# A change to a kernel

A Trainium2 kernel in raw Bass. Each change is traced through the code before it is run; then its result is given, and at the end why.

## The inputs

The reference program's inputs, by name, type and shape:

~~~text
dense_ctx: float32 [512, 16]
ids: int32 [512, 48]
tbl_0: float32 [1000, 32]
tbl_1: float32 [12500, 32]
tbl_2: float32 [1000, 32]
tbl_3: float32 [125000, 32]
tbl_4: float32 [1000, 32]
tbl_5: float32 [125000, 32]
tbl_6: float32 [1000, 32]
tbl_7: float32 [12500, 32]
tbl_8: float32 [12500, 32]
tbl_9: float32 [1000, 32]
tbl_10: float32 [1000, 32]
tbl_11: float32 [1000, 32]
tbl_12: float32 [125000, 32]
tbl_13: float32 [125000, 32]
tbl_14: float32 [1000, 32]
tbl_15: float32 [1250, 32]
tbl_16: float32 [125000, 32]
tbl_17: float32 [12500, 32]
tbl_18: float32 [1250, 32]
tbl_19: float32 [125000, 32]
tbl_20: float32 [1000, 32]
tbl_21: float32 [1000, 32]
tbl_22: float32 [1250, 32]
tbl_23: float32 [125000, 32]
tbl_24: float32 [12500, 32]
tbl_25: float32 [1000, 32]
tbl_26: float32 [12500, 32]
tbl_27: float32 [12500, 32]
tbl_28: float32 [1000, 32]
tbl_29: float32 [1000, 32]
tbl_30: float32 [1000, 32]
tbl_31: float32 [1000, 32]
tbl_32: float32 [1250, 32]
tbl_33: float32 [1000, 32]
tbl_34: float32 [1000, 32]
tbl_35: float32 [1000, 32]
tbl_36: float32 [1250, 32]
tbl_37: float32 [1000, 32]
tbl_38: float32 [1250, 32]
tbl_39: float32 [1000, 32]
tbl_40: float32 [1250, 32]
tbl_41: float32 [1250, 32]
tbl_42: float32 [1000, 32]
tbl_43: float32 [1000, 32]
tbl_44: float32 [1000, 32]
tbl_45: float32 [1000, 32]
tbl_46: float32 [1000, 32]
tbl_47: float32 [1000, 32]
W_top1: float32 [448, 512]
b_top1: float32 [512]
W_top2: float32 [512, 256]
b_top2: float32 [256]
W_top3: float32 [256, 1]
L0_rec_W1: float32 [2304, 128]
L0_rec_b1: float32 [128]
L0_rec_W2: float32 [6144, 128]
L0_rec_b2: float32 [128]
L0_rec_W3: float32 [6144, 128]
L0_rec_b3: float32 [128]
~~~

## The kernel

This version passes the check below. Parts that the changes do not touch are left out, as marked.

~~~python
from contextlib import ExitStack
import numpy as np
import concourse.bass as bass
import concourse.mybir as mybir
ROWS = [1000, 12500, 1000, 125000, 1000, 125000, 1000, 12500, 12500, 1000, 1000, 1000, 125000, 125000,
        1000, 1250, 125000, 12500, 1250, 125000, 1000, 1000, 1250, 125000, 12500, 1000, 12500, 12500,
        1000, 1000, 1000, 1000, 1250, 1000, 1000, 1000, 1250, 1000, 1250, 1000, 1250, 1250, 1000, 1000,
        1000, 1000, 1000, 1000]
F = len(ROWS)
E = 32
B = 512
P = 128
NB = B // P
TILES = NB * E
CTX = 16
SHIFTS = F // 2 + 1
PAIRS = F * (F + 1) // 2
KT = -(-PAIRS // P)
REST = PAIRS - (KT - 1) * P
COPIES = (0, 32, 64)
STACK = COPIES[-1] + REST
assert REST <= 32
Z = KT * P
Q = 4
BANKS = F // Q
RING = 5
HID1, HID2 = 512, 256
TAKES = ("ADADADADADAD", "DADADADADADD")
A_BANKS = [[n for n in range(BANKS) if t[n] == "A"] for t in TAKES]
D_BANKS = [[n for n in range(BANKS) if t[n] == "D"] for t in TAKES]
NA = [len(a) for a in A_BANKS]
PRODS, FMAS = [Q * len(a) for a in A_BANKS], [Q * len(d) for d in D_BANKS]
CHAINS = 2
SUMS = [n + 1 for n in NA]
CHUNKS = (1, 2, 0, 3)
GATHERS, SPREAD, GROUP = 2, 8, 12
W1_SETUP = 7
SETUP = W1_SETUP + 2 * BANKS
PAIR_BANK = (1, 0, 0)
PAIRS_AT = (12, 14, 17)
LAST_USER = [max(m for m in range(BANKS) if (BANKS + m) % RING == r) for r in range(RING)]
SCALE = 4
HALF_RANGE = 2.0 ** -13
SQUARE = 2.0 ** -8
TINY = 1e-30
TINY0 = 1e-15
EXPONENT = 0x7F800000
def build(nc, ids, tables, ctx_in, select, pairs_of, w_pair, w_pair_t, w2, w3, b_cin, wt1, bt1, wt2, bt2, wt3, out):
    f32, f16, i32, u32 = mybir.dt.float32, mybir.dt.float16, mybir.dt.int32, mybir.dt.uint32
    ALU, ACT, AX = mybir.AluOpType, mybir.ActivationFunctionType, mybir.AxisListType
    with ExitStack() as stack:
        def sb(name, shape, dt=f32):
            return stack.enter_context(nc.sbuf_tensor(name, shape, dt))
        def ps(name, shape, dt=f32):
            return stack.enter_context(nc.psum_tensor(name, shape, dt))
        def sem(name):
            return stack.enter_context(nc.semaphore(name))
        def wait(eng, s, value):
            if not (isinstance(value, int) and value <= 0):
                eng.wait_ge(s, value)
# ... lines 61 to 65 left out
        prods = [work[:, 0:n0].rearrange("p (a o) -> p a o", a=NA[0]),
                 work[:, n0:n0 + n1].rearrange("p (a o) -> p a o", a=NA[1])]
        zT = work[:, n0 + n1:n0 + n1 + Z].rearrange("p (t c) -> p t c", c=P)
        w1s = sb("w1s", [P, KT, P])
        w1b = sb("w1b", [P, KT, P])
        wsq = sb("wsq", [P, KT, P])
        wst, zst = sb("wst", [P, P], f16), sb("zst", [P, P], f16)
        sel = sb("sel", [2 * F, Z], f16)
        member = sb("member", [P, KT, F])
        xs0 = sb("xs0", [P, 2, F])
        x0hl = sb("x0hl", [P, 2, P], f16)
        x0T = sb("x0T", [P, P], f16)
        mx0, sc0 = sb("mx0", [P, 2, 2]), sb("sc0", [P, 2])
# ... lines 79 to 95 left out
        part = [sb(f"part{l}", [P, Q * P]) for l in (2, 3)]
# ... lines 97 to 116 left out
        misc = [ps(f"m{n}", [P, Q * P]) for n in range(2)]
# ... lines 118 to 127 left out
        s_setup = sem("setup_done")
        s_scaled = sem("weights_scaled_in_psum")
        s_xx = sem("xx_tiles")
        s_x0 = sem("x0_scale_steps")
        s_xs0, s_x0hi, s_x0lo = sem("x0_scaled"), sem("x0_hi"), sem("x0_lo")
        s_msq = sem("layer1_unit")
        s_x0pad = sem("x0_padded")
        s_x0t = sem("x0T_ready")
        s_zt, s_zts = sem("pair_sums_in_psum"), sem("squares_saved")
        s_zst = sem("stacked_squares_ready")
        s_mpsq = sem("x0_unit_squared")
        s_l1 = sem("layer1_in_psum")
        s_m = [sem(f"merged{l}") for l in (2, 3)]
        s_pre = [sem(f"pre{l}") for l in (1, 2, 3)]
        s_relu = [sem(f"relu{l}") for l in (1, 2)]
        s_scale = [sem(f"scale{l}_steps") for l in (1, 2)]
# ... lines 144 to 147 left out
        s_prod = [sem(f"products{l}") for l in (2, 3)]
        s_fma = [sem(f"fmas{l}") for l in (2, 3)]
        s_sum = [sem(f"sums{l}") for l in (2, 3)]
        s_pool = [sem(f"pooled{l}") for l in (1, 2, 3)]
        s_xc = [sem(f"xc{l}_ready") for l in (2, 3)]
        s_tt, s_tts, s_low, s_h1p, s_h1, s_h2p, s_h2, s_yp, s_ys, s_out = (
            sem(n) for n in ("hT_in_psum", "hT_saved", "low_ready", "h1_in_psum", "h1_ready", "h2_in_psum",
                             "h2_ready", "y_in_psum", "y_saved", "y_stored"))
        def bank_done(eng, layer, tile, n):
            if n in A_BANKS[layer]:
                wait(eng, s_prod[layer], tile * PRODS[layer] + Q * (A_BANKS[layer].index(n) + 1))
            else:
                wait(eng, s_fma[layer], tile * FMAS[layer] + Q * (D_BANKS[layer].index(n) + 1))
        def steps(eng, step):
            for v in range(-4, 1):
                step(v, v % 2)
            with eng.Fori(0, (TILES - 6) // 2) as pair:
                step(pair * 2 + 1, 1)
                step(pair * 2 + 2, 0)
            for v in range(TILES - 5, TILES):
                step(v, v % 2)
        def active(tile):
            return not isinstance(tile, int) or 0 <= tile < TILES
        block = stack.enter_context(nc.Block())
        @block.sync
        def _(sp):
            sp.dma_start(ids_sb[:], ids.rearrange("(b p) f -> p b f", p=P)).then_inc(s_ids, 16)
            sp.dma_start(w1s[:], w_pair).then_inc(s_in, 16)
            sp.dma_start(w1b[:], w_pair_t).then_inc(s_in, 16)
            sp.dma_start(member[:], pairs_of).then_inc(s_in, 16)
            for l in range(3):
                sp.dma_start(brow[:, l * P:(l + 1) * P], b_cin[l].rearrange("(a n) -> a n", a=1)).then_inc(s_in, 16)
            for l, w in enumerate((w2, w3)):
                for c in range(4):
                    n = F * P // 4
                    sp.dma_start(raw[l][:, c * n:(c + 1) * n], w[:, c * n:(c + 1) * n]).then_inc(s_w[l][c], 16)
            sp.dma_start(sel[:], select).then_inc(s_sel, 16)
            sp.dma_start(low[:, :, F:F + CTX], ctx_in.rearrange("(b p) c -> p b c", p=P)).then_inc(s_top, 16)
            sp.dma_start(wt1_sb[0:F, 0, :], wt1[0:F, :]).then_inc(s_top, 16)
            sp.dma_start(wt1_sb[F:F + CTX, 0, :], wt1[F + 3 * P:F + 3 * P + CTX, :]).then_inc(s_top, 16)
            sp.dma_start(wt1_sb[:, 1:4, :], wt1[F:F + 3 * P, :].rearrange("(c p) n -> p c n", p=P)).then_inc(s_top, 16)
            sp.dma_start(wt2_sb[:], wt2.rearrange("(c p) n -> p c n", p=P)).then_inc(s_top, 16)
            with nc.allow_non_contiguous_dma(reason="a few hundred bias and weight scalars"):
                sp.dma_start(wt3_sb[:], wt3.rearrange("(c p) n -> p (c n)", p=P)).then_inc(s_top, 16)
                sp.dma_start(bt1_sb[:], bt1.rearrange("(c p) -> p c", p=P)).then_inc(s_top, 16)
                sp.dma_start(bt2_sb[:], bt2.rearrange("(c p) -> p c", p=P)).then_inc(s_top, 16)
            def transpose_x0(t, parity):
                wait(sp, s_x0lo, t + 1)
                wait(sp, s_zt, t * 3)
                sp.dma_start(x0T[:], x0hl[:, parity, :], transpose=True).then_inc(s_x0t, 16)
            def transpose_x(l, t, parity):
                wait(sp, s_lo[l], t + 1)
                wait(sp, s_y[l], (t - 1) * BANKS)
                sp.dma_start(xT[l][:, parity, 0, :], hi[l][:], transpose=True).then_inc(s_xt[l], 16)
                sp.dma_start(xT[l][:, parity, 1, :], lo[l][:], transpose=True).then_inc(s_xt[l], 16)
            def step(v, parity):
                t0, t1, t2 = v + 3, v + 2, v + 1
                if active(t0):
                    transpose_x0(t0, 1 - parity)
                if active(t1):
                    transpose_x(0, t1, parity)
                if active(t2):
                    transpose_x(1, t2, 1 - parity)
            for v in range(-4, TILES):
                step(v, v % 2)
            sp.wait_ge(s_ys, 1)
            sp.dma_start(out.rearrange("n a -> a n"), y_sb[:]).then_inc(s_out, 16)
            sp.wait_ge(s_out, 16)
        @block.gpsimd
        def _(pool):
            def gather(b, fields, landed=None):
                for f in fields:
                    pool.indirect_dma_start(
                        emb[:, b, f, :], None, tables[f],
                        bass.IndirectOffsetOnAxis(ap=ids_sb[:, b, f:f + 1], axis=0)).then_inc(landed or s_gather[b], 16)
            def spread(b, e0, n):
                t0 = b * E + e0
                src = emb[:, b, :, e0:e0 + n].rearrange("p f e -> p e f")
                pool.wait_ge(s_gather[b], 16 * F)
                pool.tensor_copy(xx[:, t0:t0 + n, :], src).then_inc(s_xx, n)
            pool.memset(x0hl[:], 0.0).then_inc(s_x0pad, 1)
            pool.memset(eye32[:], 0.0).then_inc(s_const, 1)
            pool.memset(eye16[:], 0.0).then_inc(s_const, 1)
            pool.memset(ones[:], 1.0).then_inc(s_const, 1)
            pool.wait_ge(s_const, 3)
            for m in (eye32, eye16):
                pool.affine_select(out=m[:], in_=m[:], compare_op=ALU.not_equal, fill=1.0, base=0,
                                   pattern=[[-1, P]], channel_multiplier=1).then_inc(s_const, 1)
            pool.wait_ge(s_ids, 16)
            for f, landed in zip(range(0, F, GROUP), s_first):
                gather(0, range(f, f + GROUP), landed)
            def sums(layer, tile):
                s, done = s_sum[layer], tile * SUMS[layer]
                p, a = prods[layer], part[layer]
                def written(m):
                    wait(pool, s_prod[layer], tile * PRODS[layer] + (m + 1) * Q)
                wait(pool, s, done)
                written(1)
                pool.tensor_tensor(a[:], p[:, 0, :], p[:, 1, :], ALU.add).then_inc(s, 1)
                for m in range(2, NA[layer]):
                    written(m)
                    wait(pool, s, done + m - 1)
                    pool.tensor_tensor(a[:], a[:], p[:, m, :], ALU.add).then_inc(s, 1)
                n = NA[layer] - 1
                wait(pool, s, done + n)
                pool.tensor_tensor(a[:, 0:2 * P], a[:, 0:2 * P], a[:, 2 * P:4 * P], ALU.add).then_inc(s, 1)
                wait(pool, s, done + n + 1)
                wait(pool, s_m[layer], tile)
                pool.tensor_tensor(psum[layer][:], a[:, 0:P], a[:, P:2 * P], ALU.add).then_inc(s, 1)
            def x0_scaled(t):
                wait(pool, s_x0, t * 2 + SCALE)
                wait(pool, s_x0lo, t)
                pool.tensor_tensor(xs0[:], xx[:, bass.ds(t, 2), :], sc0[:].unsqueeze(2).to_broadcast([P, 2, F]),
                                   ALU.mult).then_inc(s_xs0, 2)
            def x0_lo(t):
                wait(pool, s_x0hi, t + 2)
                pool.tensor_tensor(x0hl[:, :, F:2 * F], xs0[:], x0hl[:, :, 0:F], ALU.subtract).then_inc(s_x0lo, 2)
            def step(v, parity, b=None, fields=(), columns=None):
                if parity == 0 and active(v + 4):
                    x0_scaled(v + 4)
                gather(b, fields[0:1])
                if active(v + 1):
                    sums(0, v + 1)
                if parity == 0 and active(v + 4):
                    x0_lo(v + 4)
                gather(b, fields[1:2])
                if columns:
                    spread(b, *columns)
                if active(v):
                    sums(1, v)
            for v in range(-4, 1):
                step(v, v % 2)
            for b in range(NB):
                v = b * E + 1
                if b + 1 < NB:
                    for f in range(0, F, GATHERS):
                        step(v, v % 2, b + 1, fields=range(f, f + GATHERS))
                        v += 1
                    for e in range(0, E, SPREAD):
                        step(v, v % 2, b + 1, columns=(e, SPREAD))
                        v += 1
                    end = (b + 1) * E
                else:
                    end = TILES - 6
                with pool.Fori(0, (end + 1 - v) // 2) as pair:
                    step(pair * 2 + v, 1)
                    step(pair * 2 + v + 1, 0)
            for v in range(TILES - 5, TILES):
                step(v, v % 2)
        @block.tensor
        def _(pe):
            pe.wait_ge(s_const, 5)
            pe.wait_ge(s_in, 6 * 16)
            nc.tensor.matmul(misc[1][:, 0:3 * P], ones[:], brow[:], start=True, stop=True).then_inc(s_wpe, 1)
            pe.wait_ge(s_setup, 1)
            for k in range(KT):
                ins = nc.tensor.matmul(misc[0][0:F, 0:P], member[:, k, :], w1s[:, k, :], start=k == 0, stop=k == KT - 1)
            ins.then_inc(s_wpe, 1)
            pe.wait_ge(s_wchain, 10)
            for g in range(2):
                ins = nc.tensor.transpose(misc[0][0:1, g * P:(g + 1) * P], wmax[:, 8 + g:9 + g], eye32[:])
            ins.then_inc(s_wpe, 1)
            pe.wait_ge(s_wchain, 13)
            nc.tensor.matmul(misc[1][:, 0:2], ones[:], wmaxr[:, 4:6], start=True, stop=True).then_inc(s_wpe, 1)
            pe.wait_ge(s_sel, 16)
            pe.wait_ge(s_setup, SETUP)
            def pair_sums(t, g):
                if g == 0:
                    wait(pe, s_x0t, (t + 1) * 16)
                    wait(pe, s_zts, (t - 1) * 3 + 1)
                elif g == 1:
                    wait(pe, s_pool[0], t + 1)
                else:
                    wait(pe, s_zts, t * 3 + 2)
                for k in range(4 * g, min(4 * g + 4, KT)):
                    ins = nc.tensor.matmul(misc[PAIR_BANK[g]][:, (k % 4) * P:(k % 4 + 1) * P],
                                           sel[:, k * P:(k + 1) * P], x0T[0:2 * F, :], start=True, stop=True)
                ins.then_inc(s_zt, 1)
            def layer1(t, c):
                if c == 0:
                    wait(pe, s_zts, t * 3 + 3)
                    wait(pe, s_zst, t + 1)
                for k in (2 * c, 2 * c + 1):
                    z, w = (zT[:, k, :], wsq[:, k, :]) if k < KT - 1 else (zst[0:STACK, :], wst[0:STACK, :])
                    ins = nc.tensor.matmul(misc[0][:, 0:P], z, w, start=k == 0, stop=k == KT - 1)
                if 2 * c + 2 == KT:
                    ins.then_inc(s_l1, 1)
            def y_item(layer, t, m, parity):
                if m == 0:
                    wait(pe, s_xt[layer], (t + 1) * 32)
                dst = ybank[(layer * BANKS + m) % RING]
                cols = slice(m * Q * P, (m + 1) * Q * P)
                for i, (a, w) in enumerate(((0, whi), (0, wlo), (1, whi))):
                    ins = nc.tensor.matmul(dst[:], xT[layer][:, parity, a, :], w[layer][:, cols], start=i == 0, stop=i == 2)
                ins.then_inc(s_y[layer], 1)
            def bank_free(v, n):
                for back, first in ((0, n - RING), (1, 2 * BANKS - 1)):
                    for i in range(first, -1, -1):
                        layer, tile = i // BANKS, v + 1 - i // BANKS - back
                        if i % RING == n % RING and active(tile):
                            return bank_done(pe, layer, tile, i % BANKS)
            def step(v, parity):
                t0, t1, t2, t3 = v + 3, v + 2, v + 1, v
                for n in range(2 * BANKS):
                    if n in PAIRS_AT and active(t0):
                        pair_sums(t0, PAIRS_AT.index(n))
                    if 1 <= n < 6 and active(t1):
                        layer1(t1, n - 1)
                    layer, tile = (0, t2) if n < BANKS else (1, t3)
                    if active(tile):
                        bank_free(v, n)
                        y_item(layer, tile, n % BANKS, (1 - parity, parity)[layer])
            steps(pe, step)
            last = TILES - 1
            pe.wait_ge(s_top, 8 * 16)
            for l in (0, 1):
                pe.wait_ge(s_pool[l], TILES + 1)
                bank_done(pe, 1, last, LAST_USER[l])
                for b in range(NB):
                    ins = nc.tensor.transpose(ybank[l][:, b * P:(b + 1) * P], pooled[:, b, l, :], eye32[:])
                ins.then_inc(s_tt, 1)
            pe.wait_ge(s_low, NB)
            bank_done(pe, 1, last, LAST_USER[2])
            for b in range(NB):
                ins = nc.tensor.transpose(ybank[2][0:F + CTX, b * P:(b + 1) * P], low[:, b, :], eye32[:])
            ins.then_inc(s_tt, 1)
            wait(pe, s_zts, TILES * 3)
            h1bank = [misc[0], misc[1], ybank[3], ybank[4]]
            bank_done(pe, 1, last, LAST_USER[3])
            bank_done(pe, 1, last, LAST_USER[4])
            for i, c in enumerate(CHUNKS):
                if i == 2:
                    pe.wait_ge(s_pool[2], TILES + 1)
                    for b in range(NB):
                        ins = nc.tensor.transpose(ends[:, b * P:(b + 1) * P], pooled[:, b, 2, :], eye32[:])
                    ins.then_inc(s_tt, 1)
                pe.wait_ge(s_tts, i + 1)
                k = F + CTX if c == 0 else P
                for m in range(HID1 // P):
                    ins = nc.tensor.matmul(h1bank[m][:], wt1_sb[0:k, c, m * P:(m + 1) * P], hT[0:k, c, :],
                                           start=i == 0, stop=c == 3)
                    if c == 3:
                        ins.then_inc(s_h1p, 1)
            for c in range(HID1 // P):
                pe.wait_ge(s_h1, c + 1)
                for m in range(HID2 // P):
                    ins = nc.tensor.matmul(ybank[m][:], wt2_sb[:, c, m * P:(m + 1) * P], h1[:, c, :],
                                           start=c == 0, stop=c == HID1 // P - 1)
                    if c == HID1 // P - 1:
                        ins.then_inc(s_h2p, 1)
            for c in range(HID2 // P):
                pe.wait_ge(s_h2, c + 1)
                ins = nc.tensor.matmul(ybank[2][0:1, :], wt3_sb[:, c:c + 1], h2[:, c, :],
                                       start=c == 0, stop=c == HID2 // P - 1)
            ins.then_inc(s_yp, 1)
        @block.scalar
        def _(act):
            act.wait_ge(s_wchain, 16)
            for l in range(2):
                nc.scalar.activation(whi[l][:], raw[l], ACT.Copy, scale=winv[:, 0:1]).then_inc(s_split, 1)
                for n in range(BANKS):
                    i = l * BANKS + n
                    if i >= RING:
                        act.wait_ge(s_setup, W1_SETUP + i - RING + 1)
                    nc.scalar.activation(ybank[i % RING][:], raw[l][:, n * Q * P:(n + 1) * Q * P], ACT.Copy,
                                         scale=winv[:, 0:1]).then_inc(s_scaled, 1)
            act.wait_ge(s_setup, SETUP)
            act.wait_ge(s_x0pad, 1)
            def products(layer, t, m, parity):
                a = A_BANKS[layer].index(m)
                bank = ybank[(layer * BANKS + m) % RING]
                if a == 0:
                    wait(act, s_xc[layer], t + 1)
                wait(act, s_y[layer], t * BANKS + m + 1)
                wait(act, s_sum[layer], (t - 1) * SUMS[layer] + max(a, 1))
                for k in range(Q):
                    j = m * Q + k
                    nc.scalar.activation(prods[layer][:, a, k * P:(k + 1) * P], bank[:, k * P:(k + 1) * P],
                                         ACT.Copy, scale=xc[layer][:, parity, j:j + 1]).then_inc(s_prod[layer], 1)
            def x0_hi(t):
                wait(act, s_xs0, t + 2)
                wait(act, s_x0t, t * 16)
                nc.scalar.activation(x0hl[:, :, 0:F], xs0[:], ACT.Copy).then_inc(s_x0hi, 2)
            def x0_unit(t):
                wait(act, s_x0, t * 2 + 3)
                wait(act, s_pre[0], t)
                nc.scalar.activation(mpsq[:], mp0[:], ACT.Square).then_inc(s_mpsq, 2)
                wait(act, s_mpsq, t + 2)
                nc.scalar.activation(msq[:], mpsq[:], ACT.Copy, scale=zunit[:]).then_inc(s_msq, 2)
            def square_pairs(t, g):
                wait(act, s_zt, t * 3 + g + 1)
                if g == 0:
                    wait(act, s_l1, t)
                n = min(4, KT - 1 - 4 * g)
                if g == 2:
                    rest = misc[PAIR_BANK[g]][0:STACK, n * P:(n + 1) * P]
                    nc.scalar.activation(zst[0:STACK, :], rest, ACT.Square, scale=SQUARE)
                    nc.scalar.activation(misc[PAIR_BANK[g]][0:STACK, (n + 1) * P:(n + 2) * P], rest, ACT.Square,
                                         scale=SQUARE)
                nc.scalar.activation(zT[:, 4 * g:4 * g + n, :].rearrange("p t c -> p (t c)"),
                                     misc[PAIR_BANK[g]][:, 0:n * P], ACT.Square, scale=SQUARE).then_inc(s_zts, 1)
            def relu(l, t):
                wait(act, s_pre[l], t + 1)
                wait(act, s_scale[l], t * SCALE)
                nc.scalar.activation(outp[l], outp[l], ACT.Relu, accum_out=tot[l][:, 0:1]).then_inc(s_relu[l], 1)
            def hi_part(l, t):
                wait(act, s_scale[l], t * SCALE + 4)
                wait(act, s_fma[l], (t - 1) * FMAS[l])
                wait(act, s_xt[l], t * 32)
                nc.scalar.activation(hi[l][:], outp[l], ACT.Copy, scale=sc[l][:]).then_inc(s_hi[l], 1)
            def columns(l, t, parity):
                nc.scalar.activation(xc[l][:, parity, :], xx[:, bass.ds(t, 1), :].rearrange("p a f -> p (a f)"),
                                     ACT.Copy, scale=mpw[l][:]).then_inc(s_xc[l], 1)
            def step(v, parity):
                t0, t1, t2, t3 = v + 3, v + 2, v + 1, v
                other = 1 - parity
                for n in range(2 * BANKS):
                    if n in A_BANKS[0] and active(t2):
                        products(0, t2, n, other)
                    if n - BANKS in A_BANKS[1] and active(t3):
                        products(1, t3, n - BANKS, parity)
                    if n == 4 and active(t1):
                        relu(0, t1)
                    if n == 6 and parity == 1 and active(v + 3):
                        x0_unit(v + 3)
                    if n == 10 and parity == 0 and active(v + 4):
                        x0_hi(v + 4)
                    if n == 8 and active(t1):
                        hi_part(0, t1)
                        columns(0, t1, parity)
                    if n in PAIRS_AT and active(t0):
                        square_pairs(t0, PAIRS_AT.index(n))
                    if n == 17 and active(t2):
                        relu(1, t2)
                    if n == 21 and active(t2):
                        hi_part(1, t2)
                        columns(1, t2, other)
            steps(act, step)
            for i, c in enumerate(CHUNKS):
                k = F + CTX if c == 0 else P
                act.wait_ge(s_tt, i + 1)
                nc.scalar.activation(hT[0:k, c, :], (ybank[2], ybank[0], ybank[1], ends)[c][0:k, :], ACT.Copy).then_inc(s_tts, 1)
            act.wait_ge(s_top, 8 * 16)
            h1bank = [misc[0], misc[1], ybank[3], ybank[4]]
            for m in range(HID1 // P):
                act.wait_ge(s_h1p, m + 1)
                nc.scalar.activation(h1[:, m, :], h1bank[m][:], ACT.Relu, bias=bt1_sb[:, m:m + 1]).then_inc(s_h1, 1)
            for m in range(HID2 // P):
                act.wait_ge(s_h2p, m + 1)
                nc.scalar.activation(h2[:, m, :], ybank[m][:], ACT.Relu, bias=bt2_sb[:, m:m + 1]).then_inc(s_h2, 1)
            act.wait_ge(s_yp, 1)
            nc.scalar.activation(y_sb[:], ybank[2][0:1, :], ACT.Copy).then_inc(s_ys, 1)
        @block.vector
        def _(dve):
            for l in range(3):
                nc.vector.memset(pooled[:, :, l, :], 0.0).then_inc(s_pool[l], 1)
            def raw_max(l):
                for c in range(4):
                    dve.wait_ge(s_w[l][c], 16)
                    n = F * P // 4
                    nc.vector.tensor_reduce(wmax[:, 4 * l + c:4 * l + c + 1], raw[l][:, c * n:(c + 1) * n], axis=AX.X,
                                            op=ALU.max, apply_absolute_value=True).then_inc(s_wchain, 1)
            dve.wait_ge(s_in, 6 * 16)
            nc.vector.tensor_tensor(w1s[:], w1s[:], w1b[:], ALU.add).then_inc(s_setup, 1)
            dve.wait_ge(s_setup, 1)
            nc.vector.tensor_scalar(wsq[:], w1s[:], 0.5, None, ALU.mult).then_inc(s_setup, 1)
            dve.wait_ge(s_wpe, 1)
            nc.vector.tensor_copy(bcin[:].rearrange("p l o -> p (l o)"), misc[1][:, 0:3 * P]).then_inc(s_setup, 1)
            raw_max(0)
            dve.wait_ge(s_wpe, 2)
            dve.wait_ge(s_setup, 2)
            nc.vector.scalar_tensor_tensor(wsq[0:F, 0, :], misc[0][0:F, 0:P], -0.5, w1s[0:F, 0, :], ALU.mult,
                                           ALU.add).then_inc(s_setup, 1)
            dve.wait_ge(s_setup, 4)
            nc.vector.tensor_reduce(wmax[:, 9:10], wsq[:].rearrange("p t o -> p (t o)"), axis=AX.X, op=ALU.max,
                                    apply_absolute_value=True).then_inc(s_wchain, 1)
            raw_max(1)
            dve.wait_ge(s_wchain, 9)
            nc.vector.tensor_reduce(wmax[:, 8:9], wmax[:, 0:8], axis=AX.X, op=ALU.max).then_inc(s_wchain, 1)
            dve.wait_ge(s_wpe, 3)
            nc.vector.tensor_reduce(wmaxr[:, 0:2], misc[0][0:1, 0:2 * P].rearrange("p (g n) -> p g n", g=2), axis=AX.X,
                                    op=ALU.max).then_inc(s_wchain, 1)
            dve.wait_ge(s_wchain, 11)
            nc.vector.tensor_scalar(wmaxr[:, 2:4], wmaxr[:, 0:2], TINY, HALF_RANGE, ALU.max, ALU.mult).then_inc(s_wchain, 1)
            dve.wait_ge(s_wchain, 12)
            nc.vector.tensor_scalar(wmaxr[:, 4:6].bitcast(u32), wmaxr[:, 2:4].bitcast(u32), EXPONENT, None,
                                    ALU.bitwise_and).then_inc(s_wchain, 1)
            dve.wait_ge(s_wpe, 4)
            nc.vector.tensor_copy(wpow[:], misc[1][:, 0:2]).then_inc(s_wchain, 1)
            dve.wait_ge(s_wchain, 14)
            nc.vector.reciprocal(winv[:], wpow[:]).then_inc(s_wchain, 1)
            nc.vector.tensor_scalar(zunit[:], wpow[:, 1:2], SQUARE ** -2, None, ALU.mult).then_inc(s_wchain, 1)
            dve.wait_ge(s_wchain, 15)
            nc.vector.tensor_scalar(wsq[:], wsq[:], winv[:, 1:2], None, ALU.mult).then_inc(s_setup, 1)
            dve.wait_ge(s_setup, 5)
            nc.vector.tensor_copy(wst[:], wsq[:, KT - 1, :]).then_inc(s_setup, 1)
            dve.wait_ge(s_setup, 6)
            rows = slice(COPIES[2], COPIES[2] + REST)
            nc.vector.tensor_tensor(wst[rows, :], wsq[rows, KT - 1, :], wst[rows, :], ALU.subtract).then_inc(s_setup, 1)
            for i in range(2 * BANKS):
                l, n = i // BANKS, i % BANKS
                cols = slice(n * Q * P, (n + 1) * Q * P)
                dve.wait_ge(s_scaled, i + 1)
                nc.vector.tensor_tensor(wlo[l][:, cols], ybank[i % RING][:], whi[l][:, cols],
                                        ALU.subtract).then_inc(s_setup, 1)
            def spread(g, e0, e1):
                fields = slice(g * GROUP, (g + 1) * GROUP)
                return nc.vector.tensor_copy(xx[:, e0:e1, fields], emb[:, 0, fields, e0:e1].rearrange("p f e -> p e f"))
# ... lines 556 to 561 left out
            def x0_scale(t, i):
                s, done = s_x0, t * 2
                if i == 0:
                    wait(dve, s_xx, t + 2)
                    nc.vector.tensor_reduce(mx0[:, 0, :], xx[:, bass.ds(t, 2), :], axis=AX.X, op=ALU.max,
                                            apply_absolute_value=True).then_inc(s, 1)
                elif i == 1:
                    wait(dve, s, done + 1)
                    nc.vector.tensor_scalar(mx0[:, 1, :], mx0[:, 0, :], TINY0, HALF_RANGE, ALU.max, ALU.mult).then_inc(s, 1)
                elif i == 2:
                    wait(dve, s, done + 2)
                    wait(dve, s_msq, t)
                    nc.vector.tensor_scalar(mp0[:].bitcast(u32), mx0[:, 1, :].bitcast(u32), EXPONENT, None,
                                            ALU.bitwise_and).then_inc(s, 1)
                else:
                    wait(dve, s, done + 3)
                    wait(dve, s_xs0, t)
                    nc.vector.reciprocal(sc0[:], mp0[:]).then_inc(s, 1)
            def stacked_lo(t):
                rows = slice(COPIES[1], COPIES[1] + REST)
                wait(dve, s_zts, t * 3 + 3)
                nc.vector.tensor_tensor(zst[rows, :], misc[0][rows, 2 * P:3 * P], zst[rows, :],
                                        ALU.subtract).then_inc(s_zst, 1)
            def fma(layer, t, q, parity):
                m, k = D_BANKS[layer][q // Q], q % Q
                j, c = m * Q + k, k % CHAINS
                if q == 0:
                    wait(dve, s_xc[layer], t + 1)
                if k == 0:
                    wait(dve, s_y[layer], t * BANKS + m + 1)
                y = ybank[(layer * BANKS + m) % RING][:, k * P:(k + 1) * P]
                col = xc[layer][:, parity, j:j + 1]
                mine = acc[layer][:, c * P:(c + 1) * P]
                if q == 0:
                    ins = nc.vector.scalar_tensor_tensor(mine, y, col, bcin[:, layer + 1, :], ALU.mult, ALU.add)
                elif q < CHAINS:
                    ins = nc.vector.tensor_scalar(mine, y, col, None, ALU.mult)
                else:
                    wait(dve, s_fma[layer], t * FMAS[layer] + q - CHAINS + 1)
                    dst = chain_end[layer][c] if q >= FMAS[layer] - CHAINS else mine
                    ins = nc.vector.scalar_tensor_tensor(dst, y, col, mine, ALU.mult, ALU.add)
                ins.then_inc(s_fma[layer], 1)
            def merge(layer, t, i):
                if i == 0:
                    wait(dve, s_fma[layer], (t + 1) * FMAS[layer] - 1)
                    wait(dve, s_sum[layer], (t + 1) * SUMS[layer])
                    nc.vector.tensor_tensor(msum[layer][:], chain_end[layer][0], psum[layer][:],
                                            ALU.add).then_inc(s_m[layer], 1)
                else:
                    wait(dve, s_fma[layer], (t + 1) * FMAS[layer])
                    wait(dve, s_m[layer], t + 1)
                    nc.vector.tensor_tensor(outp[layer + 1], chain_end[layer][1], msum[layer][:],
                                            ALU.add).then_inc(s_pre[layer + 1], 1)
            def pre1(t, parity):
                wait(dve, s_l1, t + 1)
                wait(dve, s_msq, t + 1)
                nc.vector.scalar_tensor_tensor(outp[0], outp[0], msq[:, parity:parity + 1], bcin[:, 0, :], ALU.mult,
                                               ALU.add).then_inc(s_pre[0], 1)
            def scale(l, t, i):
                s, done = s_scale[l], t * SCALE
                if i == 0:
                    wait(dve, s_relu[l], t + 1)
                    nc.vector.tensor_scalar(tot[l][:, 1:2], tot[l][:, 0:1], TINY, HALF_RANGE, ALU.max,
                                            ALU.mult).then_inc(s, 1)
                elif i == 1:
                    wait(dve, s, done + 1)
                    nc.vector.tensor_scalar(mp[l][:].bitcast(u32), tot[l][:, 1:2].bitcast(u32), EXPONENT, None,
                                            ALU.bitwise_and).then_inc(s, 1)
                elif i == 2:
                    wait(dve, s, done + 2)
                    wait(dve, s_hi[l], t)
                    nc.vector.reciprocal(sc[l][:], mp[l][:]).then_inc(s, 1)
                else:
                    wait(dve, s_xc[l], t)
                    nc.vector.tensor_scalar(mpw[l][:], mp[l][:], wpow[:, 0:1], None, ALU.mult).then_inc(s, 1)
            def lo_part(l, t):
                wait(dve, s_hi[l], t + 1)
                wait(dve, s_xt[l], t * 32)
                nc.vector.scalar_tensor_tensor(lo[l][:], outp[l], sc[l][:], hi[l][:], ALU.mult,
                                               ALU.subtract).then_inc(s_lo[l], 1)
            def over_e(l, t):
                wait(dve, s_pre[l], t + 1)
                wait(dve, s_pool[l], t + 1)
                dst = pooled[:, bass.ds(t >> 5, 1), l, :].rearrange("p a o -> p (a o)")
                nc.vector.scalar_tensor_tensor(dst, outp[l], 0.0, dst, ALU.max, ALU.add).then_inc(s_pool[l], 1)
            def x0_over_e(b):
                nc.vector.tensor_reduce(low[:, b, 0:F], emb[:, b, :, :], axis=AX.X, op=ALU.add).then_inc(s_low, 1)
            def step(v, parity):
                t1, t2, t3 = v + 2, v + 1, v
                other = 1 - parity
                if isinstance(v, int) and v == TILES - 1:
                    x0_over_e(NB - 1)
                for n in range(2 * BANKS):
                    layer, m = n // BANKS, n % BANKS
                    if m not in D_BANKS[layer]:
                        continue
                    for k in range(Q):
                        if active((t2, t3)[layer]):
                            fma(layer, (t2, t3)[layer], D_BANKS[layer].index(m) * Q + k, (other, parity)[layer])
                        if n == 1 and parity == 0 and active(v + 4):
                            x0_scale(v + 4, k)
                        if n == 5 and active(t3 - 1):
                            if k == 0:
                                merge(1, t3 - 1, 0)
                            if k == 2:
                                merge(1, t3 - 1, 1)
                        if n == 3 and k == 3 and active(t1):
                            pre1(t1, parity)
                        if n == 7 and active(t1):
                            scale(0, t1, k)
                        if n == 9 and active(t1):
                            if k == 1:
                                lo_part(0, t1)
                            if k == 3:
                                over_e(0, t1)
                        if n == 11 and k == 0 and active(t3 - 1):
                            over_e(2, t3 - 1)
                        if n == 16 and active(t2):
                            if k == 1:
                                merge(0, t2, 0)
                            if k == 3:
                                merge(0, t2, 1)
                        if n == 20 and active(t2):
                            scale(1, t2, k)
                        if n == 22 and k == 0 and active(t1 + 1):
                            stacked_lo(t1 + 1)
                        if n == 22 and active(t2):
                            if k == 1:
                                lo_part(1, t2)
                            if k == 3:
                                over_e(1, t2)
                    if n == 14 and isinstance(v, int) and TILES - NB <= v < TILES - 1:
                        x0_over_e(v - TILES + NB)
            steps(dve, step)
            for i in range(2):
                merge(1, TILES - 1, i)
            over_e(2, TILES - 1)
def pair_rows():
    pairs = [(i, (i + d) % F) for d in range(SHIFTS) for i in range(F)][:PAIRS]
    first = np.array([i * F + j for i, j in pairs])
    second = np.array([j * F + i for i, j in pairs])
    return first, second
def kernel(**inputs):
# ... lines 705 to 708 left out
    def given(name, a):
        a = np.ascontiguousarray(a)
        arrays[name] = a
        return nc.dram_tensor(name, a.shape, mybir.dt.from_np(a.dtype), kind="ExternalInput").ap()
    first, second = pair_rows()
    w1 = np.asarray(inputs["L0_rec_W1"])
    def copied(a):
        for c in COPIES[1:]:
            a[Z - P + c:Z - P + c + REST] = a[Z - P:Z - P + REST]
        return a
    def by_tile(a):
        return a.reshape(KT, P, -1).transpose(1, 0, 2)
    def weights(rows, off_diagonal):
        w = np.zeros((Z, P), w1.dtype)
        w[off_diagonal:PAIRS] = w1[rows[off_diagonal:]]
        return by_tile(copied(w))
# ... lines 725 to 745 left out
    out = nc.dram_tensor("out", (B, 1), mybir.dt.float32, kind="ExternalOutput").ap()
# ... lines 747 to 750 left out
~~~

## The check

Each version is built for the chip and then run in the instruction-level simulator with its race detector on. The run must end, and the outputs must be finite and agree with the reference within bounds. A version can fail by a data race, a semaphore race, a deadlock, NaN or inf, wrong values, a read of memory that it has not written, or a refusal by the build. The simulator fills memory that was never written with NaN and refuses most reads of bytes that still belong to an earlier tile.

## Change 1, to the kernel above

~~~diff
--- before.py
+++ after.py
@@ -31,10 +31,13 @@
 NA = [len(a) for a in A_BANKS]
 PRODS, FMAS = [Q * len(a) for a in A_BANKS], [Q * len(d) for d in D_BANKS]
 CHAINS = 2
-SUMS = [n + 1 for n in NA]
+SUMS = [n - 1 for n in NA]
+ADDED = 2
 CHUNKS = (1, 2, 0, 3)
 GATHERS, SPREAD, GROUP = 2, 8, 12
-W1_SETUP = 7
+W1_SETUP = 8
+KF = KT - 1
+L1_PASSES = 3 * KF + 1
 SETUP = W1_SETUP + 2 * BANKS
 PAIR_BANK = (1, 0, 0)
 PAIRS_AT = (12, 14, 17)
@@ -69,7 +72,9 @@
         w1s = sb("w1s", [P, KT, P])
         w1b = sb("w1b", [P, KT, P])
         wsq = sb("wsq", [P, KT, P])
-        wst, zst = sb("wst", [P, P], f16), sb("zst", [P, P], f16)
+        w1h, w1l = sb("w1h", [P, KT, P], f16), sb("w1l", [P, KF, P], f16)
+        zh, zl = sb("zh", [P, KF, P], f16), sb("zl", [P, KF, P], f16)
+        wst, zst = w1h[:, KF, :], sb("zst", [P, P], f16)
         sel = sb("sel", [2 * F, Z], f16)
         member = sb("member", [P, KT, F])
         xs0 = sb("xs0", [P, 2, F])
@@ -134,7 +139,8 @@
         s_x0pad = sem("x0_padded")
         s_x0t = sem("x0T_ready")
         s_zt, s_zts = sem("pair_sums_in_psum"), sem("squares_saved")
-        s_zst = sem("stacked_squares_ready")
+        s_zst, s_zl = sem("stacked_squares_ready"), sem("squares_lo")
+        s_dma = [sem(f"products{l}_added") for l in (2, 3)]
         s_mpsq = sem("x0_unit_squared")
         s_l1 = sem("layer1_in_psum")
         s_m = [sem(f"merged{l}") for l in (2, 3)]
@@ -201,13 +207,13 @@
                 sp.dma_start(xT[l][:, parity, 0, :], hi[l][:], transpose=True).then_inc(s_xt[l], 16)
                 sp.dma_start(xT[l][:, parity, 1, :], lo[l][:], transpose=True).then_inc(s_xt[l], 16)
             def step(v, parity):
-                t0, t1, t2 = v + 3, v + 2, v + 1
+                t0, t1, t3 = v + 3, v + 2, v
+                if active(t3):
+                    transpose_x(1, t3, parity)
                 if active(t0):
                     transpose_x0(t0, 1 - parity)
                 if active(t1):
                     transpose_x(0, t1, parity)
-                if active(t2):
-                    transpose_x(1, t2, 1 - parity)
             for v in range(-4, TILES):
                 step(v, v % 2)
             sp.wait_ge(s_ys, 1)
@@ -236,24 +242,37 @@
             pool.wait_ge(s_ids, 16)
             for f, landed in zip(range(0, F, GROUP), s_first):
                 gather(0, range(f, f + GROUP), landed)
-            def sums(layer, tile):
-                s, done = s_sum[layer], tile * SUMS[layer]
+            def written(layer, tile, m):
+                wait(pool, s_prod[layer], tile * PRODS[layer] + (m + 1) * Q)
+            def add_by_dma(layer, tile):
+                p = prods[layer]
+                written(layer, tile, 2 * ADDED - 1)
+                pool.dma_start(p[:, 0:ADDED, :], p[:, ADDED:2 * ADDED, :], accum_op=ALU.add).then_inc(s_dma[layer], 16)
+            def sum_rest(layer, tile):
+                wait(pool, s_sum[layer], tile * SUMS[layer])
+                for m in range(2 * ADDED + 1, NA[layer]):
+                    written(layer, tile, m)
+                    pool.tensor_tensor(part[layer][:], prods[layer][:, m - 1, :], prods[layer][:, m, :],
+                                       ALU.add).then_inc(s_sum[layer], 1)
+            def sum_all(layer, tile):
+                s, n = s_sum[layer], tile * SUMS[layer] + NA[layer] - 2 * ADDED - 1
                 p, a = prods[layer], part[layer]
-                def written(m):
-                    wait(pool, s_prod[layer], tile * PRODS[layer] + (m + 1) * Q)
-                wait(pool, s, done)
-                written(1)
-                pool.tensor_tensor(a[:], p[:, 0, :], p[:, 1, :], ALU.add).then_inc(s, 1)
-                for m in range(2, NA[layer]):
-                    written(m)
-                    wait(pool, s, done + m - 1)
-                    pool.tensor_tensor(a[:], a[:], p[:, m, :], ALU.add).then_inc(s, 1)
-                n = NA[layer] - 1
-                wait(pool, s, done + n)
+                wait(pool, s_dma[layer], (tile + 1) * 16)
+                if NA[layer] == 2 * ADDED + 1:
+                    written(layer, tile, 2 * ADDED)
+                wait(pool, s, n)
+                for m in range(ADDED):
+                    rest = p[:, 2 * ADDED, :] if m == 0 and NA[layer] == 2 * ADDED + 1 else a[:]
+                    pool.tensor_tensor(a[:], rest, p[:, m, :], ALU.add).then_inc(s, 1)
+                    n += 1
+                    wait(pool, s, n)
                 pool.tensor_tensor(a[:, 0:2 * P], a[:, 0:2 * P], a[:, 2 * P:4 * P], ALU.add).then_inc(s, 1)
-                wait(pool, s, done + n + 1)
+                wait(pool, s, n + 1)
                 wait(pool, s_m[layer], tile)
                 pool.tensor_tensor(psum[layer][:], a[:, 0:P], a[:, P:2 * P], ALU.add).then_inc(s, 1)
+            def squares_lo(t):
+                wait(pool, s_zts, t * 3 + 3)
+                pool.tensor_tensor(zl[:], zT[:, 0:KF, :], zh[:], ALU.subtract).then_inc(s_zl, 1)
             def x0_scaled(t):
                 wait(pool, s_x0, t * 2 + SCALE)
                 wait(pool, s_x0lo, t)
@@ -263,18 +282,27 @@
                 wait(pool, s_x0hi, t + 2)
                 pool.tensor_tensor(x0hl[:, :, F:2 * F], xs0[:], x0hl[:, :, 0:F], ALU.subtract).then_inc(s_x0lo, 2)
             def step(v, parity, b=None, fields=(), columns=None):
+                t0, t2, t3 = v + 3, v + 1, v
+                if active(t3 - 1):
+                    sum_all(1, t3 - 1)
+                if active(t2):
+                    add_by_dma(0, t2)
                 if parity == 0 and active(v + 4):
                     x0_scaled(v + 4)
-                gather(b, fields[0:1])
-                if active(v + 1):
-                    sums(0, v + 1)
+                gather(b, fields)
                 if parity == 0 and active(v + 4):
                     x0_lo(v + 4)
-                gather(b, fields[1:2])
+                if active(t2):
+                    sum_rest(0, t2)
+                    sum_all(0, t2)
+                if active(t3):
+                    add_by_dma(1, t3)
+                if active(t0):
+                    squares_lo(t0)
                 if columns:
                     spread(b, *columns)
-                if active(v):
-                    sums(1, v)
+                if active(t3):
+                    sum_rest(1, t3)
             for v in range(-4, 1):
                 step(v, v % 2)
             for b in range(NB):
@@ -286,14 +314,10 @@
                     for e in range(0, E, SPREAD):
                         step(v, v % 2, b + 1, columns=(e, SPREAD))
                         v += 1
-                    end = (b + 1) * E
-                else:
-                    end = TILES - 6
-                with pool.Fori(0, (end + 1 - v) // 2) as pair:
-                    step(pair * 2 + v, 1)
-                    step(pair * 2 + v + 1, 0)
-            for v in range(TILES - 5, TILES):
-                step(v, v % 2)
+                while v < min((b + 1) * E + 1, TILES):
+                    step(v, v % 2)
+                    v += 1
+            sum_all(1, TILES - 1)
         @block.tensor
         def _(pe):
             pe.wait_ge(s_const, 5)
@@ -323,14 +347,20 @@
                     ins = nc.tensor.matmul(misc[PAIR_BANK[g]][:, (k % 4) * P:(k % 4 + 1) * P],
                                            sel[:, k * P:(k + 1) * P], x0T[0:2 * F, :], start=True, stop=True)
                 ins.then_inc(s_zt, 1)
+            l1_passes = [(zh, w1h, k) for k in range(KF)] + [(zh, w1l, k) for k in range(KF)] + \
+                [(zst, wst, None)] + [(zl, w1h, k) for k in range(KF)]
             def layer1(t, c):
                 if c == 0:
                     wait(pe, s_zts, t * 3 + 3)
-                    wait(pe, s_zst, t + 1)
-                for k in (2 * c, 2 * c + 1):
-                    z, w = (zT[:, k, :], wsq[:, k, :]) if k < KT - 1 else (zst[0:STACK, :], wst[0:STACK, :])
-                    ins = nc.tensor.matmul(misc[0][:, 0:P], z, w, start=k == 0, stop=k == KT - 1)
-                if 2 * c + 2 == KT:
+                for i in range(L1_PASSES * c // 5, L1_PASSES * (c + 1) // 5):
+                    if i == 2 * KF:
+                        wait(pe, s_zst, t + 1)
+                    if i == 2 * KF + 1:
+                        wait(pe, s_zl, t + 1)
+                    z, w, k = l1_passes[i]
+                    z, w = (z[0:STACK, :], w[0:STACK, :]) if k is None else (z[:, k, :], w[:, k, :])
+                    ins = nc.tensor.matmul(misc[0][:, 0:P], z, w, start=i == 0, stop=i == L1_PASSES - 1)
+                if c == 4:
                     ins.then_inc(s_l1, 1)
             def y_item(layer, t, m, parity):
                 if m == 0:
@@ -419,7 +449,7 @@
                 if a == 0:
                     wait(act, s_xc[layer], t + 1)
                 wait(act, s_y[layer], t * BANKS + m + 1)
-                wait(act, s_sum[layer], (t - 1) * SUMS[layer] + max(a, 1))
+                wait(act, s_sum[layer], t * SUMS[layer])
                 for k in range(Q):
                     j = m * Q + k
                     nc.scalar.activation(prods[layer][:, a, k * P:(k + 1) * P], bank[:, k * P:(k + 1) * P],
@@ -438,12 +468,15 @@
                 wait(act, s_zt, t * 3 + g + 1)
                 if g == 0:
                     wait(act, s_l1, t)
-                n = min(4, KT - 1 - 4 * g)
+                    wait(act, s_zl, t)
+                n = min(4, KF - 4 * g)
                 if g == 2:
                     rest = misc[PAIR_BANK[g]][0:STACK, n * P:(n + 1) * P]
                     nc.scalar.activation(zst[0:STACK, :], rest, ACT.Square, scale=SQUARE)
                     nc.scalar.activation(misc[PAIR_BANK[g]][0:STACK, (n + 1) * P:(n + 2) * P], rest, ACT.Square,
                                          scale=SQUARE)
+                nc.scalar.activation(zh[:, 4 * g:4 * g + n, :].rearrange("p t c -> p (t c)"),
+                                     misc[PAIR_BANK[g]][:, 0:n * P], ACT.Square, scale=SQUARE)
                 nc.scalar.activation(zT[:, 4 * g:4 * g + n, :].rearrange("p t c -> p (t c)"),
                                      misc[PAIR_BANK[g]][:, 0:n * P], ACT.Square, scale=SQUARE).then_inc(s_zts, 1)
             def relu(l, t):
@@ -477,11 +510,11 @@
                         columns(0, t1, parity)
                     if n in PAIRS_AT and active(t0):
                         square_pairs(t0, PAIRS_AT.index(n))
-                    if n == 17 and active(t2):
+                    if n == 22 and active(t2):
                         relu(1, t2)
-                    if n == 21 and active(t2):
-                        hi_part(1, t2)
-                        columns(1, t2, other)
+                    if n == 1 and active(t3):
+                        hi_part(1, t3)
+                        columns(1, t3, parity)
             steps(act, step)
             for i, c in enumerate(CHUNKS):
                 k = F + CTX if c == 0 else P
@@ -540,10 +573,11 @@
             dve.wait_ge(s_wchain, 15)
             nc.vector.tensor_scalar(wsq[:], wsq[:], winv[:, 1:2], None, ALU.mult).then_inc(s_setup, 1)
             dve.wait_ge(s_setup, 5)
-            nc.vector.tensor_copy(wst[:], wsq[:, KT - 1, :]).then_inc(s_setup, 1)
+            nc.vector.tensor_copy(w1h[:], wsq[:]).then_inc(s_setup, 1)
             dve.wait_ge(s_setup, 6)
+            nc.vector.tensor_tensor(w1l[:], wsq[:, 0:KF, :], w1h[:, 0:KF, :], ALU.subtract).then_inc(s_setup, 1)
             rows = slice(COPIES[2], COPIES[2] + REST)
-            nc.vector.tensor_tensor(wst[rows, :], wsq[rows, KT - 1, :], wst[rows, :], ALU.subtract).then_inc(s_setup, 1)
+            nc.vector.tensor_tensor(wst[rows, :], wsq[rows, KF, :], wst[rows, :], ALU.subtract).then_inc(s_setup, 1)
             for i in range(2 * BANKS):
                 l, n = i // BANKS, i % BANKS
                 cols = slice(n * Q * P, (n + 1) * Q * P)
@@ -660,15 +694,17 @@
                             fma(layer, (t2, t3)[layer], D_BANKS[layer].index(m) * Q + k, (other, parity)[layer])
                         if n == 1 and parity == 0 and active(v + 4):
                             x0_scale(v + 4, k)
-                        if n == 5 and active(t3 - 1):
+                        if n == 3 and active(t3):
                             if k == 0:
-                                merge(1, t3 - 1, 0)
-                            if k == 2:
-                                merge(1, t3 - 1, 1)
+                                lo_part(1, t3)
+                            if k == 1:
+                                over_e(1, t3)
                         if n == 3 and k == 3 and active(t1):
                             pre1(t1, parity)
                         if n == 7 and active(t1):
                             scale(0, t1, k)
+                        if n == 9 and k % 2 == 0 and active(t3 - 1):
+                            merge(1, t3 - 1, k // 2)
                         if n == 9 and active(t1):
                             if k == 1:
                                 lo_part(0, t1)
@@ -676,20 +712,12 @@
                                 over_e(0, t1)
                         if n == 11 and k == 0 and active(t3 - 1):
                             over_e(2, t3 - 1)
-                        if n == 16 and active(t2):
-                            if k == 1:
-                                merge(0, t2, 0)
-                            if k == 3:
-                                merge(0, t2, 1)
-                        if n == 20 and active(t2):
-                            scale(1, t2, k)
+                        if n == 20 and k % 2 == 1 and active(t2):
+                            merge(0, t2, k // 2)
                         if n == 22 and k == 0 and active(t1 + 1):
                             stacked_lo(t1 + 1)
-                        if n == 22 and active(t2):
-                            if k == 1:
-                                lo_part(1, t2)
-                            if k == 3:
-                                over_e(1, t2)
+                        if n == 23 and active(t2):
+                            scale(1, t2, k)
                     if n == 14 and isinstance(v, int) and TILES - NB <= v < TILES - 1:
                         x0_over_e(v - TILES + NB)
             steps(dve, step)
~~~

### Trace

**Step 1. The hunks.**
- Constants: `KT` = 10, `KF` = 9, `NA` = [6, 5], `PRODS` = [24, 20], new `SUMS` = [5, 4], `ADDED` = 2, `W1_SETUP` = 8, `L1_PASSES` = 28.
- New f16 tensors `w1h`, `w1l`, `zh`, `zl`; `wst` becomes `w1h[:, 9, :]`. New semaphores `s_zl`, `s_dma`.
- SP: `transpose_x(1, ·)` moves to tile v, first in the step.
- Pool: `sums` is replaced by `add_by_dma`, `sum_rest` and `sum_all`; `squares_lo` is new; the loop is unrolled.
- PE: `layer1` runs 28 f16 passes into `misc[0][:, 0:P]`.
- ACT: new `s_sum` wait, a `zh` write, moved `relu(1)`, `hi_part(1)`, `columns(1)`.
- DVE: `w1h`/`w1l` setup; moved merges, `scale(1)`, `lo_part(1)`, `over_e(1)`.

**Step 2. Setup counts and space.** DVE increments `s_setup` for the add, the 0.5 multiply, `bcin`, the diagonal fix, the scale, the `w1h` copy, `w1l` and the `wst` rows: 8, equal to `W1_SETUP`. Both subtractions follow `wait_ge(s_setup, 6)`. One touches `w1h[:, 0:9]`, the other `w1h[:, 9]`, which are disjoint. SBUF grows by 2560 + 3·2304 − 256 = 9216 bytes per partition. The total cannot be formed, because lines 61 to 116 are partly left out.

**Step 3. `s_sum` counts.** Layer 0: `sum_rest` runs m = 5 only and adds `p4 + p5` (1 increment). `sum_all` starts at n = 5t + 1 and makes two adds and two folds, 5 in all. Layer 1: `range(5, 5)` is empty, n = 4t, and the adds are `p4 + p0`, `a + p1` and two folds, 4 in all. Both match `SUMS`.

The DMA adds p2 into p0 and p3 into p1, so each product counts once. The Trainium skill, "DMA: Bandwidth & Descriptors", allows accumulation only from GpSimd, which is the issuing engine here. It also asks that nothing else touch those bytes before the semaphore completes.
- Writer before the DMA: `written(layer, tile, 3)` waits for 16 products.
- Reader after it: `wait(pool, s_dma, (tile + 1) * 16)`.
- Next writer: ACT waits `s_sum ≥ t * SUMS`, the last fold of tile t−1, which lies behind that `s_dma` wait.
- One DMA per layer is in flight, since tile t+1's products need `sum_all(t)`.

**Step 4. Does any wait close a cycle?** In step v, Pool begins with `sum_all(1, v−1)`. It needs the product of layer-1 bank 9 (ACT n=21, step v−1) and `s_m[1] ≥ v−1`, from `merge(1, v−2)` at DVE n=9 of step v−1. Both lie in the earlier step.
- `sum_all(0, v+1)` needs ACT n=10 and the merge from step v−1. It feeds DVE n=20 `merge(0)`, then ACT n=22 `relu(1)`, then DVE n=23 `scale(1)`.
- In the next step, ACT n=1 `hi_part(1)` feeds DVE n=3 `lo_part(1)`, then SP's first transpose, then PE n=12.
- `add_by_dma(1, v)` needs ACT n=19, whose `s_sum[1] ≥ 4v` came from the head of this Pool step.
- `squares_lo(v+3)` needs ACT n=17. PE waits for it at i=19, which is c=3 (16..21), n=4 of the next step.
- DVE indices 3, 9, 20, 22 and 23 are all D banks.
- Ends: step −1 does `relu(1, 0)` and step 0 does `hi_part(1, 0)`. The closing `sum_all(1, 127)` serves the closing merge.

Every wait listed here points backwards in the common order, so no cycle shows.

**Step 5. `zh`, `zl`, `zT`.** ACT writes `zh` with no increment and then `zT` with `s_zts`. The `zh` write relies on the later ACT instruction's increment. The Trainium skill, "PSUM — Partial Sum Buffer", gives the ScalarE queue as strict FIFO and says an engine-attached increment fires on completion. That covers PE and Pool through `s_zts ≥ 3t+3`.
- Overwriting for tile t waits on `s_l1 ≥ t` and `s_zl ≥ t` at g=0.
- Pool's write of `zl(t)` against PE's read of `zl(t−1)`: `s_zts ≥ 3t+3` lies behind ACT's `s_l1 ≥ t`, which closes it.

**Step 6. `hi`, `lo`, `xc`, `mpw` of layer 1.** `hi_part` keeps `s_xt ≥ 32t`. `columns(1, v, parity)` overwrites tile v−2's slot; `s_fma ≥ (v−1)·FMAS` covers its DVE readers, and ACT's wait `s_sum ≥ (v−1)·SUMS` in `products(1, v−1)` covers ACT's own reads in `products(1, v−2)`. `mpw` is rewritten after `s_xc ≥ t`. `transpose_x(1, v, parity)` waits `s_y ≥ (v−1)·12` and matches PE's `parity`. All four are ordered.

**Step 7. `outp[1]` and `outp[2]`.** Their definition is left out. The previous readers are `over_e` on DVE and `hi_part` on ACT. `lo_part(1)` waits `s_hi` earlier in DVE's queue, and later semaphore chains follow before each merge writes. No unordered pair shows in the printed lines.

**Step 8. Is bank `misc[0]` still exclusive when `layer1` starts?** It is one 2 KiB bank, `[P, 512]` fp32. DVE reads it in step v at n=22:

`nc.vector.tensor_tensor(zst[rows, :], misc[0][rows, 2 * P:3 * P], zst[rows, :], ...)`, rows 32..55, incrementing `s_zst` to t+1 for t = v+3.

PE writes `misc[0][:, 0:P]` on all 128 partitions from n=1 of step v+1. The removed line `wait(pe, s_zst, t + 1)` stood before the first matmul. It now stands at i = 18, in c=3. Matmuls 0..17 have only `s_zts ≥ 3t+3`, the same wait `stacked_lo` has. Does another PE wait imply `stacked_lo`?
- Steady state: PE waits before n=1 come from `bank_free`. For n=23 it picks i=18, layer-1 bank 6, a D bank (DVE n=18). For n=0 of the next step, back=1 from i=23 finds i=20, bank 8, `s_fma[1]` up to DVE n=20. The `bank_free` of n=1 is issued after `layer1(t1, 0)` and picks i=21, an A bank. `s_xt[0]` for t2 comes from `lo_part(0)` at n=9 of step v. `stacked_lo` sits after the k=0 fma of n=22, later than all of these. It is not implied.
- First trip: in step −3, PE runs only `pair_sums(0, ·)`. In step −2, `layer1(0, 0)` waits `s_zts ≥ 3` and starts at once, with no active `y_item` ahead. DVE in step −3 waits on the same `s_zts ≥ 3` and reads rows 32..55 of the bank. Both engines are released by one increment.

The Trainium skill, "PSUM — Partial Sum Buffer", states that a TensorE write and a VectorE read on one bank and quadrant collide even at disjoint columns. Partitions 32..63 are a quadrant the matmul writes, so columns 0:128 against 256:384 give no protection. Nothing orders the pair.

**Step 9. Numerics.** `zh·w1h + zh·w1l + zl·w1h` plus the stacked tile drops only the lo·lo term. `start` is set at i=0 and clears bits, not data, so the squares at columns 256:384 survive.

**Step 10. Weighing.** Counts, operand legality and wait order hold. The bank access in step 8 is unordered on every schedule, from tile 0 onward, and comes before any accumulate DMA is issued. An SBUF overflow at build time cannot be excluded, but the printed lines do not show one. The forecast is a PSUM bank conflict on `misc[0]` between `layer1` and `stacked_lo`.

Verdict before the run: it fails with a data race (chance of passing: 22 in 100).

### Result

The version failed with a data race.

~~~text
PsumBankConflict: PSUM bank conflict (core 0): PE WRITE(m0) and the earlier DVE READ(m0) both use PSUM bank 5, partitions 32-63, and nothing orders them: the earlier instruction is DVE instruction #61 and engine PE is only synchronized with DVE instructions through #60.
Prior Instruction I-8871 : DVE TensorTensor wait:S[squares_saved]>=3 out=[dt.float16@zst_set+4096:[[128, 24], [1, 128]]] in=[dt.float32@m0_set+16640:[[512, 24], [1, 128]], dt.float16@zst_set+4096:[[128, 24], [1, 128]]] op=AluOpType.subtract  update:S[stacked_squares_ready]++1
Current Instruction I-6415 :  PE Matmult wait:S[squares_saved]>=3 out=[dt.float32@m0_set:[[512, 128], [1, 128]]] in=[dt.float16@w1h_set:[[1280, 128], [1, 128]], dt.float16@zh_set:[[1152, 128], [1, 128]]] start_tensor_calc=True stop_tensor_calc=False tile_size=(128, 128) tile_position=(0, 0) 
~~~

## Trying a fix

Step 8 found this fault. PE I-6415, the `start` matmul of `layer1(0, 0)`, and DVE I-8871, `stacked_lo(0)`, both wait only for `squares_saved` >= 3. They meet in bank 5, partitions 32-63. The moved `s_zst` wait must again precede pass 0. DVE instruction #61 then precedes the write.

~~~diff
--- before.py
+++ after.py
@@ -353,7 +353,6 @@
                 if c == 0:
                     wait(pe, s_zts, t * 3 + 3)
+                    wait(pe, s_zst, t + 1)
                 for i in range(L1_PASSES * c // 5, L1_PASSES * (c + 1) // 5):
-                    if i == 2 * KF:
-                        wait(pe, s_zst, t + 1)
                     if i == 2 * KF + 1:
                         wait(pe, s_zl, t + 1)
~~~

The wait now holds all 28 passes behind `stacked_lo(t)`, and the single later use at i = 18 needs no second wait. `stacked_lo(v + 3)` sits at DVE n=22, before PE reaches n=1 of step v+1, so no cycle appears. No count or tensor changes. The remaining risk is a fault this one hid: the accumulate DMA, or a PSUM bank behind the left-out `outp` and `chain_end`. The printed waits show neither, so a pass is likelier. Chance of passing: 80 in 100.

The patched version passed the check.

The pass confirms that the restored wait closes the conflict on `misc[0]` and that no further fault is reported; the patched version was not run on a chip. The patch cures the fault. It gives up the overlap of the early `layer1` passes with `stacked_lo`, which the bank rule forbids anyway. The f16 passes, the accumulate DMA and the moved merges stay, and none of those hunks was tested alone. The printed lines show no second place to mend.

## Why change 1 failed

The deciding rule is the one cited in step 8 from the Trainium skill's PSUM page: two engines may not use one bank and quadrant at once, even at disjoint columns. Before the change, `wait(pe, s_zst, t + 1)` under `c == 0` did two things: it ordered the data of the stacked pass, and it protected the read in `stacked_lo`. A chip would be harmed where the two overlap (not run): the page reports error 1004 and mostly wrong data for the colliding reader, here the lo rows of `zst`.

The trace in hindsight. The forecast was right, and step 8 decided it. Step 7's list of readers is inexact: `lo_part` and `relu` also read `outp[1]`, and `hi_part` never reads `outp[2]`. Step 2 could not total SBUF and step 7 rested on the left-out definition of `outp`. The failing run reached the simulator, which settles the space doubt. The patched version differs only in that wait, so the check raised nothing on the counts, wait order and `outp` ordering of steps 3 to 7.

To carry over. When a semaphore wait is moved from the start of a matmul group to the pass that consumes its data, check what else it ordered: list every VectorE or ScalarE access to the same PSUM bank and quadrant, at any columns, and confirm that something still orders it, before or after, against each matmul of the group that writes there.
